# A change to a kernel

A Trainium2 kernel in raw Bass. Each change is traced through the code before it is run; then its result is given, and at the end why.

## The inputs

The reference program's inputs, by name, type and shape:

~~~text
L0_attn_x: float32 [1, 2048, 512]
L0_attn_Wqk_w: float32 [128, 512]
L0_attn_Wqk_b: float32 [128]
L0_attn_Wv_w: float32 [64, 512]
L0_attn_Wv_b: float32 [64]
L0_attn_Wo_w: float32 [512, 64]
L0_attn_Wo_b: float32 [512]
L0_ffn_gate_w: float32 [8, 512]
L0_ffn_gate_b: float32 [8]
L0_ffn_expert_w: float32 [8, 512, 512]
L0_ffn_expert_b: float32 [8, 512]
L0_c: float32 [1, 512]
L0_wmod: float32 [512, 3072]
L1_attn_W_in: float32 [2048, 512]
L1_attn_conv_w: float32 [1024, 4]
L1_attn_conv_b: float32 [1024]
L1_attn_Wx: float32 [64, 1024]
L1_attn_dt_ln_w: float32 [32]
L1_attn_b_ln_w: float32 [16]
L1_attn_c_ln_w: float32 [16]
L1_attn_Wdt: float32 [1024, 32]
L1_attn_dt_bias: float32 [1024]
L1_attn_A: float32 [1024, 16]
L1_attn_D_param: float32 [1024]
L1_attn_W_out: float32 [512, 1024]
L1_ffn_up: float32 [16, 32, 128]
L1_ffn_down: float32 [16, 128, 32]
L1_ffn_perm: int32 [512]
L1_c: float32 [1, 512]
L1_wmod: float32 [512, 3072]
~~~

## The kernel

This version passes the check below. Parts that the changes do not touch are left out, as marked.

~~~python
from contextlib import ExitStack
import concourse.bass as bass
from concourse import mybir
F32 = mybir.dt.float32
BF16 = mybir.dt.bfloat16
U32 = mybir.dt.uint32
I32 = mybir.dt.int32
ALU = mybir.AluOpType
ACT = mybir.ActivationFunctionType
AX = mybir.AxisListType
P = 128
T = 2048
D = 512
KT = D // P
W = 512
NCH = T // W
HEADS, E = 8, 8
PARTS = 3
PAIRS = PARTS * PARTS
QROWS = PAIRS * E
PAD = slice(64, 96)
EXPERTS = 8
LN_EPS = 1e-5
SHIFT_A, SCALE_A, GATE_A, SHIFT_B, SCALE_B, GATE_B = range(6)
# ... lines 25 to 40 left out
    def sem(name):
        made = ctx.enter_context(nc.semaphore(prefix + "_" + name))
        if used is not None:
            used.append(made)
        return made
    return sem
class LayerNorm:
    def __init__(self, nc, ctx, prefix, consts, psum, stat_bank, x, centred, scale, shift):
        sb, sem = sb_alloc(ctx, nc), sem_alloc(ctx, nc, prefix, consts.used)
        self.nc, self.c, self.x, self.centred = nc, consts, x, centred
# ... lines 51 to 53 left out
        self.rstd = sb(prefix + "_rstd", [P, NCH, W // P])
# ... lines 55 to 57 left out
        (self.mean_done, self.centred_done, self.square_done, self.sd_set, self.var_done, self.sd_done, self.turn_done, self.rstd_done, self.spread_done,
         self.norm_done, self.h_done) = (sem(n) for n in (
             "mean_done centred_done square_done sd_set var_done sd_done turn_done rstd_done spread_done norm_done h_done").split())
# ... lines 61 to 70 left out
    def centre(self, dve, i):
        nc, sl = self.nc, slice(i * W, (i + 1) * W)
        dve.wait_ge(self.mean_done, i + 1)
        nc.vector.tensor_tensor(self.centred[:, :, sl], self.x[:, :, sl], self.ps_mean[i].unsqueeze(1).to_broadcast([P, KT, W]),
                                ALU.subtract).then_inc(self.centred_done, 1)
    def squares(self, act, i):
        nc = self.nc
        act.wait_ge(self.centred_done, i + 1)
        nc.scalar.activation(self.square[:, i], self.centred[:, :, i * W:(i + 1) * W], ACT.Square).then_inc(self.square_done, 1)
    def variance(self, pe):
# ... lines 81 to 85 left out
        last.then_inc(self.var_done, 1)
    def clear(self, dve):
        self.nc.vector.memset(self.sd[:], 0.0).then_inc(self.sd_set, 1)
    def deviation(self, act):
        act.wait_ge(self.var_done, 1)
        act.wait_ge(self.sd_set, 1)
        for i in range(NCH):
            r = slice(32 * i, 32 * i + 1)
            self.nc.scalar.activation(self.sd[r, :], self.ps_var[r, :], ACT.Sqrt, bias=self.c.ln_eps[r, 0:1]).then_inc(self.sd_done, 1)
    def turn(self, pe):
        pe.wait_ge(self.sd_done, NCH)
# ... lines 97 to 99 left out
    def inverse(self, dve):
        dve.wait_ge(self.turn_done, 1)
        turned = self.ps_sd.rearrange("p (t i c) -> p i t c", i=NCH, c=32)
        self.nc.vector.reciprocal(self.rstd[:], turned[:, :, :, 0]).then_inc(self.rstd_done, 1)
    def spread(self, pe, i):
        nc = self.nc
        pe.wait_ge(self.rstd_done, 1)
        for t in range(W // P):
            last = nc.tensor.matmul(self.ps_mean[i][:, t * P:(t + 1) * P], self.rstd[:, i, t:t + 1].to_broadcast([P, P]),
                                    self.c.ident[:], start=True, stop=True)
        last.then_inc(self.spread_done, 1)
    def normalise(self, dve, i):
        nc, sl = self.nc, slice(i * W, (i + 1) * W)
        dve.wait_ge(self.spread_done, i + 1)
        nc.vector.tensor_tensor(self.centred[:, :, sl], self.centred[:, :, sl], self.ps_mean[i].unsqueeze(1).to_broadcast([P, KT, W]),
                                ALU.mult).then_inc(self.norm_done, 1)
    def modulate(self, act, i):
        nc = self.nc
        act.wait_ge(self.norm_done, i + 1)
        for k in range(KT):
            last = nc.scalar.activation(self.h[:, i % 2, k, :], self.centred[:, k, i * W:(i + 1) * W], ACT.Identity,
                                        bias=self.shift[:, k:k + 1], scale=self.scale[:, k:k + 1])
        last.then_inc(self.h_done, 1)
class Consts:
    pass
class Modulation:
    def __init__(self, nc, ctx, layer, d, g, wmod, psum, bank):
        sb, sem = sb_alloc(ctx, nc), sem_alloc(ctx, nc, f"mod{layer}", g.used)
# ... lines 128 to 160 left out
    def rows(self, act):
# ... lines 162 to 174 left out
    def finish(self, dve):
# ... lines 176 to 183 left out
        nc.vector.tensor_scalar(scales, scales, 1.0, None, ALU.add).then_inc(step, 1)
        nc.vector.tensor_scalar(self.sign[:], gates, 0.0, 2.0, ALU.is_ge, ALU.mult).then_inc(step, 1)
        nc.vector.scalar_tensor_tensor(self.mag[:], gates, -1.0, gates, ALU.mult, ALU.max).then_inc(step, 1)
# ... lines 187 to 189 left out
        nc.vector.tensor_scalar(self.sign[:], self.sign[:], -1.0, None, ALU.add).then_inc(step, 1)
        dve.wait_ge(step, 7)
        nc.vector.tensor_tensor(gates, self.sign[:], self.mag[:], ALU.mult).then_inc(step, 1)
def qkv(nc, d, g, scratch):
    with ExitStack() as ctx:
        sb, sem = sb_alloc(ctx, nc), sem_alloc(ctx, nc, "qkv", g.used)
# ... lines 196 to 213 left out
        split = sem("split")
# ... lines 215 to 220 left out
        def _(sp):
# ... lines 222 to 235 left out
            for i in range(NCH):
                sp.wait_ge(split, (i + 1) * SPLITS)
# ... lines 238 to 242 left out
            for a in range(PARTS):
                rows = slice(a * PARTS * E, (a + 1) * PARTS * E)
                sp.dma_start(g.q0[rows, :], scratch.parts[a, 0:E, :].unsqueeze(0).to_broadcast([PARTS, E, T])).then_inc(first_in, 16)
                sp.dma_start(g.k0[rows, :], scratch.parts[:, HEADS * E:HEADS * E + E, :]).then_inc(first_in, 16)
            sp.wait_ge(first_in, 2 * PARTS * 16)
        @block.tensor
        def _(pe):
# ... lines 250 to 262 left out
            for i in range(NCH):
                h = ln.h[:, i % 2]
                pe.wait_ge(ln.h_done, i + 1)
# ... lines 266 to 278 left out
            pe.wait_ge(ln.norm_done, NCH)
# ... lines 280 to 282 left out
        def _(dve):
# ... lines 284 to 290 left out
            def split_parts(i):
# ... lines 292 to 295 left out
                if i >= 1:
                    dve.wait_ge(split, i * SPLITS)
                nc.vector.tensor_copy(parts[:, b, 0, :], qk[:, b]).then_inc(split, 1)
                dve.wait_ge(split, i * SPLITS + 1)
                nc.vector.tensor_tensor(rest[:], qk[:, b], parts[:, b, 0, :], ALU.subtract).then_inc(split, 1)
                dve.wait_ge(split, i * SPLITS + 2)
                nc.vector.tensor_copy(parts[:, b, 1, :], rest[:]).then_inc(split, 1)
                dve.wait_ge(split, i * SPLITS + 3)
                nc.vector.tensor_tensor(rest[:], rest[:], parts[:, b, 1, :], ALU.subtract).then_inc(split, 1)
                dve.wait_ge(split, i * SPLITS + 4)
                nc.vector.tensor_copy(parts[:, b, 2, :], rest[:]).then_inc(split, 1)
# ... lines 307 to 320 left out
        def _(act):
            def out(i):
                act.wait_ge(qk_done, i + 1)
                if i >= 2:
                    act.wait_ge(split, (i - 1) * SPLITS)
# ... lines 326 to 335 left out
            mods[0].rows(act)
            act.wait_ge(mods[0].step, mods[0].STEPS)
            act.wait_ge(weights_in, 64)
            for i in range(NCH):
                if i >= 2:
                    act.wait_ge(v_done, i - 1)
                ln.modulate(act, i)
# ... lines 343 to 345 left out
            mods[1].rows(act)
def attention(nc, d, g, scratch):
# ... lines 348 to 356 left out
    FIRST_MAXES = 2 * FIRST
# ... lines 358 to 360 left out
    with ExitStack() as ctx:
        sb, sem = sb_alloc(ctx, nc), sem_alloc(ctx, nc, "att")
# ... lines 363 to 444 left out
        def _(pe):
            def max_scores(count):
                for _ in range(min(count, FIRST_MAXES + (HEADS - 1) * MAXES - len(max_issued))):
# ... lines 448 to 455 left out
                    rows = slice(0, PAD.stop if n < FIRST_MAXES else QROWS)
                    if n >= MB:
                        pe.wait_ge(max_done, n - MB + 1)
                    nc.tensor.matmul(ps_m[n % MB], q[rows, tile[m // QC]], k[rows, chunk[m % QC]],
# ... lines 460 to 494 left out
                    scores(hh, kt, 1)
                    max_scores(QC - 3)
                    if kt == 0 and before is not None:
                        weighted(*before)
                    if kt > 0:
                        weighted(hh, b, kt - 1)
                    max_scores(2)
                return hh, b, KTILES - 1
            for t in range(FIRST):
                copied_scores(t)
                max_scores(2)
            max_scores(AHEAD)
            pe.wait_ge(v_ones, 2)
            before = None
            for hh in range(HEADS):
                before = head(hh, hh % 2, before)
            weighted(*before)
        @block.scalar
        def _(act):
            act.sem_inc(exp_done, 2)
            act.sem_inc(o_out, 2)
            act.sem_inc(pv_done, RING)
            def out(hh, b, c):
                act.wait_ge(pv_done, (hh + 1) * UNITS + RING)
                act.wait_ge(o_stored[b], c * (2 * QC * 16))
                nc.scalar.copy(osb[:, b, :], ps_o).then_inc(o_out, 1)
            def head(hh, before=None):
                for u in range(UNITS):
                    act.wait_ge(scored, FIRST + hh * UNITS + u + 1)
                    act.wait_ge(pv_done, hh * UNITS + u + 1)
                    nc.scalar.activation(probs[:, u % RING, :].rearrange("p (j t) -> p j t", j=2), ps_s[u % 2],
                                         ACT.Exp).then_inc(exp_done, 1)
                    if u == 1 and before is not None:
                        out(*before)
            for t in range(FIRST):
                act.wait_ge(scored, t + 1)
                if t >= RING:
                    act.wait_ge(max_done, 2 * (t - RING + 1))
                nc.scalar.copy(probs[:, t % RING, :].rearrange("p (j t) -> p j t", j=2), ps_s[t % 2]).then_inc(exp_done, 1)
            before = None
            for hh in range(HEADS):
                head(hh, before)
                before = hh, hh % 2, hh // 2
            out(*before)
        @block.vector
        def _(dve):
            nc.vector.memset(negpart[:], 0.0)
            def row_max(hm):
                columns = QC if hm else 2
                first = FIRST_MAXES + (hm - 1) * MAXES if hm else 0
                for m in range(KTILES * columns):
                    n = first + m
                    dve.wait_ge(max_scored, n + 1)
                    if hm:
                        nc.vector.tensor_reduce(rowmax[:, m:m + 1], ps_m[n % MB], AX.X, ALU.max).then_inc(max_done, 1)
                    else:
                        dve.wait_ge(exp_done, m // 2 + 3)
                        nc.vector.tensor_tensor_scan(running[:, m], ps_m[n % MB], probs[:, m // 2 % RING, m % 2 * W:(m % 2 + 1) * W],
                                                     LOWEST, ALU.max, ALU.max).then_inc(max_done, 1)
                dve.wait_ge(max_done, first + KTILES * columns)
                found = rowmax[:] if hm else running[:, :, W - 1]
                nc.vector.tensor_reduce(negmax[:], found.rearrange("p (t c) -> p t c", c=columns),
                                        AX.X, ALU.max, negate=True).then_inc(neg_step, 1)
                dve.wait_ge(neg_step, hm * NEG + 1)
                nc.vector.tensor_copy(negpart[:, 0, 0:KTILES], negmax[:]).then_inc(neg_step, 1)
                dve.wait_ge(neg_step, hm * NEG + 2)
                nc.vector.tensor_tensor(negmax[:], negmax[:], negpart[:, 0, 0:KTILES], ALU.subtract).then_inc(neg_step, 1)
                dve.wait_ge(neg_step, hm * NEG + 3)
                nc.vector.tensor_copy(negpart[:, 1, 0:KTILES], negmax[:]).then_inc(neg_step, 1)
                dve.wait_ge(neg_step, hm * NEG + 4)
                dve.wait_ge(neg_stored, hm * 64)
                nc.vector.transpose(negturn[:].rearrange("p s c -> p (s c)"),
                                    negpart[:].rearrange("p s c -> p (s c)")).then_inc(neg_step, 1)
            for hm in range(HEADS):
                row_max(hm)
            dve.wait_ge(sums_moved, 16)
            nc.vector.reciprocal(rec[:], sums[:]).then_inc(rec_done, 1)
def experts(nc, d, g, scratch):
    TT = T // P
    TILES = TT + EXPERTS - 1
# ... lines 575 to 580 stand in the diff
        wo = sb("moe_wo", [HEADS * E + 1, D])
        wos = sb("moe_wo_gated", [FILLED, D])
        wg = sb("moe_wg", [P, KT, EXPERTS])
        bg = sb("moe_bg", [P, EXPERTS])
        be = sb("moe_be", [EXPERTS, D])
        bes = sb("moe_be_gated", [EXPERTS, D])
        we = sb("moe_we", [P, EXPERTS, KT, D])
        order = sb("moe_order", [P, 2, P])
        first = sb("moe_first", [P, EXPERTS, TT])
        iota = sb("moe_iota", [P, EXPERTS])
        starts = sb("moe_starts", [P, TT])
        tiles = sb("moe_tiles", [P, TILES])
        rows = sb("moe_rows", [P, len(ROW), D])
        att = sb("moe_att", [FILLED, T])
        rec = sb("moe_rec", [HEADS * E, T])
        turned = rec[0:EXPERTS, :]
        x = sb("moe_x", [P, TT, D])
        h = sb("moe_h", [P, TT, D])
        back = h
        ht = sb("moe_ht", [P, 2, D])
        stat = sb("moe_stat", [P, TT, 6])
        meanvar = sb("moe_meanvar", [P, TT, 2])
        sd = sb("moe_sd", [P, TT])
        rstd = sb("moe_rstd", [P, TT])
        logit = sb("moe_logit", [P, TT, EXPERTS])
        top = sb("moe_top", [P, TT])
        chosen = sb("moe_chosen", [P, TT])
        onehot = sb("moe_onehot", [P, TT, EXPERTS])
        total = sb("moe_total", [P, EXPERTS, TT])
        upto = sb("moe_upto", [P, EXPERTS, TT])
        place = sb("moe_place", [P, EXPERTS, TT])
        count = sb("moe_count", [P, EXPERTS])
        ends = sb("moe_ends", [P, EXPERTS])
        base = sb("moe_base", [P, EXPERTS])
        past = sb("moe_past", [P, TILES, EXPERTS])
        owner = sb("moe_owner", [P, TILES])
        owner_int = sb("moe_owner_int", [P, TILES], I32)
        pos = sb("moe_pos", [P, TT])
        pos_int = sb("moe_pos_int", [P, TT], U32)
        zeros = sb("moe_zeros", [P, D])
        srt = sb("moe_sorted", [P, LOADS, D])
        y = sb("moe_y", [P, YSLOTS, D])
        x2t = sb("moe_x2t", [P, KT, W])
        psum = ctx.enter_context(nc.psum_tensor("moe_psum", [P, 8, W], F32))
        ps_rows = [psum[:, b, :] for b in (4, 5, 6, 7)]
        ps_a = [psum[:, b, :] for b in range(A_BANKS)]
        ps_gate = psum[:, 3, 0:TT * EXPERTS]
        ps_ht = [psum[:, b, :] for b in (4, 5)]
        ps_before, ps_total = psum[:, 6, 0:TT * EXPERTS], psum[:, 7, 0:TT * EXPERTS]
        ps_turn = [psum[0:EXPERTS, b, :] for b in range(NCH)]
        ps_bias = [psum[:, b, :] for b in (4, 5)]
        ps_st = [psum[:, b, :] for b in (0, 1)]
        ps_y = [psum[:, b, :] for b in (2, 3, 6)]
        ps_x2 = [psum[:, b, :] for b in (4, 5, 7)]
        weights_in, att_in, experts_in, zeros_set, zeroed = (sem(n) for n in (
# ... lines 636 to 643 stand in the diff
        scattered, st_mm, st_out, y_mm, y_done = (sem(n) for n in "scattered st_mm st_out y_mm y_done".split())
        srt_in = [sem(f"sorted{i}_in") for i in range(LOADS)]
        y_stored = [sem(f"y{i}_stored") for i in range(YSLOTS)]
        back_in = [sem(f"back{i}_in") for i in range(BACKS)]
        x2_done, x2_mm, x2_out, x2_stored = (sem(n) for n in "x2_done x2_mm x2_out x2_stored".split())
        block = ctx.enter_context(nc.Block())
        xdst = scratch.x2.rearrange("(k p) t -> p k t", p=P)
        CONSTS = ((wo, "wo"), (be, "be"), (order, "order"), (first, "first"), (iota, "iota"), (starts, "starts"), (tiles, "tiles"))
        @block.sync
        def _(sp):
            sp.dma_start(att[0:HEADS * E, :], scratch.num).then_inc(att_in, 16)
            sp.dma_start(rec[:], scratch.rec.unsqueeze(1).to_broadcast([HEADS, E, T])).then_inc(att_in, 16)
            sp.dma_start(wg[:], d["wg"].rearrange("(k p) m -> p k m", p=P)).then_inc(weights_in, 16)
            sp.dma_start(bg[:], d["bg"].to_broadcast([P, EXPERTS])).then_inc(weights_in, 16)
            for dst, name in CONSTS:
                sp.dma_start(dst[:], d[name]).then_inc(weights_in, 16)
            for i in range(NCH):
                if i >= 2:
                    sp.wait_ge(x_in[i % 2], 16 * (i // 2))
                sp.dma_start(x[:, i * TT // NCH:(i + 1) * TT // NCH], d["xt"][i * W:(i + 1) * W, :].rearrange("(t p) f -> p t f", p=P)).then_inc(x_in[i % 2], 16)
            for b in range(2):
                sp.wait_ge(x_in[b], 16 * NCH // 2)
            sp.wait_ge(zeros_set, 1)
            sp.dma_start(scratch.sorted_h.rearrange("(j p) f -> p j f", p=P), zeros[:].unsqueeze(1).to_broadcast([P, TILES, D])).then_inc(zeroed, 16)
            for e in range(EXPERTS):
                sp.dma_start(we[:, e], d["we"][e].rearrange("(k p) m -> p k m", p=P)).then_inc(experts_in, 16)
            sp.wait_ge(scattered, 16 * TT)
            for j in range(TILES):
                if j >= LOADS:
                    sp.wait_ge(st_mm, j - LOADS + 1)
                sp.dma_start(srt[:, j % LOADS], scratch.sorted_h[j * P:(j + 1) * P, :]).then_inc(srt_in[j % LOADS], 16)
            for i in range(NCH):
                sp.wait_ge(x2_out, (i + 1) * TT // NCH)
                sp.dma_start(xdst[:, :, i * W:(i + 1) * W], x2t[:]).then_inc(x2_stored, 16)
            sp.wait_ge(x2_stored, 16 * NCH)
# ... lines 679 to 688 stand in the diff
            pool.wait_ge(h_done, TT)
            for t in range(TT):
                pool.indirect_dma_start(scratch.sorted_h, bass.IndirectOffsetOnAxis(ap=pos_int[:, t:t + 1], axis=0), h[:, t], None).then_inc(scattered, 16)
            pool.wait_ge(scattered, 16 * TT)
            for s in range(YSLOTS):
                pool.wait_ge(y_stored[s], 16 * len(range(s, TILES, YSLOTS)))
            for t in range(TT):
                if t >= BACKS:
                    pool.wait_ge(back_in[t % BACKS], 16 * (t // BACKS))
                pool.indirect_dma_start(back[:, t], None, scratch.sorted_y, bass.IndirectOffsetOnAxis(ap=pos_int[:, t:t + 1], axis=0)
                                        ).then_inc(back_in[t % BACKS], 16)
        @block.tensor
        def _(pe):
            for i, which in enumerate(ROW):
                for k in range(KT):
                    last = nc.tensor.matmul(ps_rows[i][:, k * P:(k + 1) * P], g.mod[:, 0, which, k:k + 1].to_broadcast([P, P]), g.ident[:],
                                            start=True, stop=True)
                last.then_inc(rows_mm, 1)
            pe.wait_ge(weights_in, 16 * (len(CONSTS) + 2))
            pe.wait_ge(gated, 2)
            pe.wait_ge(ones_set, 3)
            pe.wait_ge(rows_out, len(ROW))
            for n in range(TT + LAG + 1):
                if n < TT:
                    if n % (TT // NCH) == 0:
                        pe.wait_ge(att_ready, n // (TT // NCH) + 1)
                    if n >= A_BANKS:
                        pe.wait_ge(x1_done, n - A_BANKS + 1)
                    nc.tensor.matmul(ps_a[n % A_BANKS], att[:, n * P:(n + 1) * P], wos[:], start=True, stop=True).then_inc(att_mm, 1)
                t = n - LAG
                if 0 <= t < TT:
                    pe.wait_ge(h_done, t + 1)
                    if t >= 2:
                        pe.wait_ge(ht_out, t - 1)
                    for k in range(KT):
                        last = nc.tensor.transpose(ps_ht[t % 2][:, k * P:(k + 1) * P], h[:, t, k * P:(k + 1) * P], g.ident[:])
                    last.then_inc(ht_mm, 1)
                t = n - LAG - 1
                if 0 <= t < TT:
                    pe.wait_ge(ht_out, t + 1)
                    out = ps_gate[:, t * EXPERTS:(t + 1) * EXPERTS]
                    for k in range(KT):
                        last = nc.tensor.matmul(out, ht[:, t % 2, k * P:(k + 1) * P], wg[:, k, :], start=(k == 0), stop=(k == KT - 1))
                    last.then_inc(gate_mm, 1)
            pe.wait_ge(chosen_done, 1)
            flat = onehot[:].rearrange("p t e -> p (t e)")
            nc.tensor.matmul(ps_before, order[:, 0], flat, start=True, stop=True)
            nc.tensor.matmul(ps_total, order[:, 1], flat, start=True, stop=True).then_inc(count_mm, 1)
            for i in range(NCH):
                for t in range(TT // NCH):
                    last = nc.tensor.transpose(ps_turn[i][:, t * P:(t + 1) * P], onehot[:, i * TT // NCH + t, :], g.ident[:])
                last.then_inc(turn_mm, 1)
            for t in range(TT):
                if t % (TT // NCH) == 0:
                    pe.wait_ge(turned_out, t // (TT // NCH) + 1)
                if t >= 2:
                    pe.wait_ge(biased, t - 1)
                nc.tensor.matmul(ps_bias[t % 2], turned[:, t * P:(t + 1) * P], bes[:], start=True, stop=True).then_inc(bias_mm, 1)
            pe.wait_ge(owner_done, 1)
            pe.wait_ge(experts_in, 16 * EXPERTS)
            def turn(j):
                pe.wait_ge(srt_in[j % LOADS], 16 * (j // LOADS + 1))
                if j >= 2:
                    pe.wait_ge(st_out, j - 1)
                for k in range(KT):
                    last = nc.tensor.transpose(ps_st[j % 2][:, k * P:(k + 1) * P], srt[:, j % LOADS, k * P:(k + 1) * P], g.ident[:])
                last.then_inc(st_mm, 1)
            turn(0)
            for j in range(TILES):
                expert = pe.value_load(owner_int[0:1, j:j + 1], min_val=0, max_val=EXPERTS - 1)
                if j + 1 < TILES:
                    turn(j + 1)
                pe.wait_ge(st_out, j + 1)
                if j >= YSLOTS:
                    pe.wait_ge(y_done, j - YSLOTS + 1)
                for k in range(KT):
                    last = nc.tensor.matmul(ps_y[j % YSLOTS], ht[:, j % 2, k * P:(k + 1) * P],
                                            we[:, bass.ds(expert, 1), k, :].rearrange("p o m -> p (o m)"), start=(k == 0), stop=(k == KT - 1))
                last.then_inc(y_mm, 1)
            for t in range(TT):
                pe.wait_ge(x2_done, t + 1)
                if t >= len(ps_x2):
                    pe.wait_ge(x2_out, t - len(ps_x2) + 1)
                for k in range(KT):
                    last = nc.tensor.transpose(ps_x2[t % len(ps_x2)][:, k * P:(k + 1) * P], x[:, t, k * P:(k + 1) * P], g.ident[:])
                last.then_inc(x2_mm, 1)
        @block.scalar
        def _(act):
            for i in range(len(ROW)):
                act.wait_ge(rows_mm, i + 1)
                nc.scalar.copy(rows[:, i], ps_rows[i]).then_inc(rows_out, 1)
            for n in range(TT + 4):
                if n < TT:
                    act.wait_ge(var_done, n + 1)
                    nc.scalar.activation(sd[:, n:n + 1], meanvar[:, n, 1:2], ACT.Sqrt, bias=g.ln_eps[:, 0:1]).then_inc(sd_done, 1)
                t = n - 4
                if t >= 0:
                    act.wait_ge(ht_mm, t + 1)
                    if t >= 2:
                        act.wait_ge(gate_mm, t - 1)
                    nc.scalar.copy(ht[:, t % 2], ps_ht[t % 2]).then_inc(ht_out, 1)
            for i in range(NCH):
                act.wait_ge(turn_mm, i + 1)
                nc.scalar.copy(turned[:, i * W:(i + 1) * W], ps_turn[i]).then_inc(turned_out, 1)
            def store(j):
                act.wait_ge(y_done, j + 1)
                act.dma_start(scratch.sorted_y[j * P:(j + 1) * P, :], y[:, j % YSLOTS]).then_inc(y_stored[j % YSLOTS], 16)
            for j in range(TILES):
                act.wait_ge(st_mm, j + 1)
                act.wait_ge(gate_mm, TT)
                if j >= 2:
                    act.wait_ge(y_mm, j - 1)
                nc.scalar.copy(ht[:, j % 2], ps_st[j % 2]).then_inc(st_out, 1)
                if j >= 3:
                    store(j - 3)
            for j in range(TILES - 3, TILES):
                store(j)
            for t in range(TT):
                act.wait_ge(x2_mm, t + 1)
                if t >= TT // NCH and t % (TT // NCH) == 0:
                    act.wait_ge(x2_stored, 16 * (t // (TT // NCH)))
                at = t % (TT // NCH) * P
                nc.scalar.copy(x2t[:, :, at:at + P], ps_x2[t % len(ps_x2)].rearrange("p (k t) -> p k t", k=KT)).then_inc(x2_out, 1)
        @block.vector
        def _(dve):
            nc.vector.memset(zeros[:], 0.0).then_inc(zeros_set, 1)
            for filled in (att, wos):
                nc.vector.memset(filled[HEADS * E:, :], 0.0).then_inc(ones_set, 1)
            dve.wait_ge(ones_set, 2)
            nc.vector.memset(att[HEADS * E:HEADS * E + 1, :], 1.0).then_inc(ones_set, 1)
            dve.wait_ge(weights_in, 16 * (len(CONSTS) + 2))
            dve.wait_ge(rows_out, len(ROW))
            nc.vector.tensor_tensor(wos[0:HEADS * E + 1], wo[:], rows[0:HEADS * E + 1, ROW[GATE_A]], ALU.mult).then_inc(gated, 1)
            nc.vector.tensor_tensor(bes[:], be[:], rows[0:EXPERTS, ROW[GATE_B]], ALU.mult).then_inc(gated, 1)
            dve.wait_ge(att_in, 32)
            for i in range(NCH):
                sl = slice(i * W, (i + 1) * W)
                nc.vector.scalar_tensor_tensor(att[0:HEADS * E, sl], att[0:HEADS * E, sl], float((HEADS * E) ** -0.5), rec[:, sl],
                                               ALU.mult, ALU.mult).then_inc(att_ready, 1)
            def residual(t):
                if t % (TT // NCH) == 0:
                    i = t // (TT // NCH)
                    dve.wait_ge(x_in[i % 2], 16 * (i // 2 + 1))
                dve.wait_ge(att_mm, t + 1)
                nc.vector.tensor_tensor(x[:, t], x[:, t], ps_a[t % A_BANKS], ALU.add).then_inc(x1_done, 1)
            def statistics(t):
                dve.wait_ge(x1_done, t + 1)
                nc.vector.bn_stats(stat[:, t], x[:, t]).then_inc(stat_done, 1)
            def variance(t):
                dve.wait_ge(stat_done, t + 1)
                nc.vector.bn_aggr(meanvar[:, t], stat[:, t]).then_inc(var_done, 1)
            def inverse(t):
                dve.wait_ge(sd_done, t + 1)
# ... lines 842 to 848 stand in the diff
                if n < TT:
                    residual(n)
                if 0 <= n - 1 < TT:
                    variance(n - 1)
                if 0 <= n - 2 < TT:
# ... lines 854 to 859 stand in the diff
            each = [P, TT, EXPERTS]
            dve.wait_ge(gate_mm, TT)
            step(nc.vector.tensor_tensor(logit[:], ps_gate.rearrange("p (t e) -> p t e", e=EXPERTS), bg[:].unsqueeze(1).to_broadcast(each), ALU.add), pick, 1)
            step(nc.vector.tensor_reduce(top[:], logit[:], AX.X, ALU.max), pick, 2)
            step(nc.vector.tensor_tensor(logit[:], logit[:], top[:].unsqueeze(2).to_broadcast(each), ALU.is_equal), pick, 3)
            step(nc.vector.scalar_tensor_tensor(logit[:], logit[:], -float(EXPERTS), iota[:].unsqueeze(1).to_broadcast(each), ALU.mult, ALU.add), pick, 4)
            step(nc.vector.tensor_reduce(chosen[:], logit[:], AX.X, ALU.min), pick, 5)
            step(nc.vector.tensor_scalar(chosen[:], chosen[:], float(EXPERTS), float(EXPERTS - 1), ALU.add, ALU.min), pick, 6)
            nc.vector.tensor_tensor(onehot[:], iota[:].unsqueeze(1).to_broadcast(each), chosen[:].unsqueeze(2).to_broadcast(each),
                                    ALU.is_equal).then_inc(chosen_done, 1)
            dve.wait_ge(count_mm, 1)
            by_expert = [P, EXPERTS, TT]
            step(nc.vector.tensor_copy(total[:], ps_total.rearrange("p (t e) -> p e t", e=EXPERTS)), place_step, 1)
            step(nc.vector.tensor_tensor_scan(upto[:].rearrange("p e t -> p (e t)"), first[:].rearrange("p e t -> p (e t)"),
                                              total[:].rearrange("p e t -> p (e t)"), 0.0, ALU.mult, ALU.add), place_step, 2)
            step(nc.vector.tensor_tensor(place[:], upto[:, :, TT - 1:TT].to_broadcast(by_expert), starts[:].unsqueeze(1).to_broadcast(by_expert),
                                         ALU.is_gt), place_step, 3)
            step(nc.vector.tensor_reduce(count[:], place[:], AX.X, ALU.add), place_step, 4)
            step(nc.vector.tensor_tensor_scan(ends[:], order[:, 1, 0:EXPERTS], count[:], 0.0, ALU.mult, ALU.add), place_step, 5)
            wide = [P, TILES, EXPERTS]
            step(nc.vector.tensor_tensor(past[:], ends[:].unsqueeze(1).to_broadcast(wide), tiles[:].unsqueeze(2).to_broadcast(wide), ALU.is_le), place_step, 6)
            step(nc.vector.tensor_reduce(owner[:], past[:], AX.X, ALU.add), place_step, 7)
            step(nc.vector.tensor_scalar(owner[:], owner[:], float(EXPERTS - 1), None, ALU.min), place_step, 8)
            nc.vector.tensor_copy(owner_int[:], owner[:]).then_inc(owner_done, 1)
            step(nc.vector.tensor_tensor(base[:], ends[:], count[:], ALU.subtract), place_step, 9)
            step(nc.vector.tensor_tensor(upto[:], upto[:], total[:], ALU.subtract), place_step, 10)
            step(nc.vector.scalar_tensor_tensor(upto[:], base[:].unsqueeze(2).to_broadcast(by_expert), float(P), upto[:], ALU.mult, ALU.add), place_step, 11)
            by_tile = logit
            step(nc.vector.tensor_tensor(by_tile[:], upto[:].rearrange("p e t -> p t e"), ps_before.rearrange("p (t e) -> p t e", e=EXPERTS), ALU.add), place_step, 12)
            step(nc.vector.tensor_tensor(by_tile[:], by_tile[:], onehot[:], ALU.mult), place_step, 13)
            step(nc.vector.tensor_reduce(pos[:], by_tile[:], AX.X, ALU.add), place_step, 14)
            nc.vector.tensor_copy(pos_int[:], pos[:]).then_inc(place_done, 1)
            for t in range(TT):
                dve.wait_ge(bias_mm, t + 1)
                nc.vector.tensor_tensor(x[:, t], x[:, t], ps_bias[t % 2], ALU.add).then_inc(biased, 1)
            for j in range(TILES):
                dve.wait_ge(y_mm, j + 1)
                if j >= YSLOTS:
                    dve.wait_ge(y_stored[j % YSLOTS], 16 * (j // YSLOTS))
                nc.vector.tensor_tensor(y[:, j % YSLOTS], ps_y[j % YSLOTS], rows[:, ROW[GATE_B]], ALU.mult).then_inc(y_done, 1)
            dve.wait_ge(biased, TT)
            for t in range(TT):
                dve.wait_ge(back_in[t % BACKS], 16 * (t // BACKS + 1))
                nc.vector.tensor_tensor(x[:, t], x[:, t], back[:, t], ALU.add).then_inc(x2_done, 1)
def state_space(nc, d, g, scratch):
    ROWS = RANK + 2 * NST
    ST = SW // P
    GROUPS = NST // NG
    J = P // 32
    UNITS = DT * GROUPS
    STEP_EXP = J * GROUPS
    HALF = DT // 2
    with ExitStack() as ctx:
        sb, sem = sb_alloc(ctx, nc), sem_alloc(ctx, nc, "ssm")
        win = sb("ssm_win", [P, KT, 2 * DI])
        wout = sb("ssm_wout", [P, DT, D])
        wx = sb("ssm_wx", [P, DT, ROWS])
        wdt = sb("ssm_wdt", [RANK, DI])
        convw = sb("ssm_convw", [P, DT, TAPS])
        convb = sb("ssm_convb", [P, DT])
        dtb = sb("ssm_dtb", [P, DT])
        amat = sb("ssm_a", [P, DT, GROUPS, J])
        dpar = sb("ssm_d", [P, DT])
        lnw = sb("ssm_lnw", [ROWS, 1])
        group = sb("ssm_group", [ROWS, 3])
        select = sb("ssm_select", [P, 32])
        conv = sb("ssm_conv", [P, DT, TAPS, P])
        x = sb("ssm_x", [P, KT, SW])
        xres = sb("ssm_xres", [P, KT, SW])
        logv = sb("ssm_logv", [P, ST])
        rstd = sb("ssm_rstd", [P, ST])
        h = sb("ssm_h", [P, 2, KT, SW])
        halo = sb("ssm_halo", [P, DT, TAPS - 1])
        upre = sb("ssm_upre", [P, 2, SW + TAPS - 1])
        u = sb("ssm_u", [P, 2, DT, SW])
        gate = sb("ssm_gate", [P, DT, SW])
        proj = sb("ssm_proj", [ROWS, SW])
        rms = sb("ssm_rms", [P, ST, 3])
        rwide = sb("ssm_rwide", [P, ST, ROWS])
        normed = sb("ssm_normed", [ROWS, SW])
# ... lines 940 to 955 left out
        (weights_in, win_in, diag_done, zeroed, x_in, mean_done, centred_done, square_done, var_done, logv_done, rstd_done, bcast_done,
         norm_done, h_done, halo_in, halo_saved, proj_done, upre_out, conv_done, conv_out, u_done, wx_done, proj_out, stat_done, rlog_done,
         rms_done, rwide_done, rb_done, normed_done, bc_stored, wdt_done, abs_done, expneg_done, soft_done, relu_done,
         delta_done, du_done, drive_stored, decay_done, input_done, scan_done, carry_done, read_done, sum_done, skip_done, summed, yraw_done,
         gate_mm, gate_out, gate_done, ygate_done, out_mm, x3_done, x3_stored, xres_in) = (sem(n) for n in (
             "weights_in win_in diag_done zeroed x_in mean_done centred_done square_done var_done logv_done rstd_done bcast_done "
             "norm_done h_done halo_in halo_saved proj_done upre_out conv_done conv_out u_done wx_done proj_out stat_done rlog_done "
             "rms_done rwide_done rb_done normed_done bc_stored wdt_done abs_done expneg_done soft_done relu_done "
             "delta_done du_done drive_stored decay_done input_done scan_done carry_done read_done sum_done skip_done summed yraw_done "
             "gate_mm gate_out gate_done ygate_done out_mm x3_done x3_stored xres_in").split())
# ... lines 966 to 995 left out
        def _(sp):
            def load_x(c):
                sp.wait_ge(h_done, c)
# ... lines 999 to 1059 left out
        def _(pool):
# ... lines 1061 to 1063 left out
            for t in range(DT):
                for k in range(TAPS):
                    nc.gpsimd.tensor_scalar(conv[:, t, k, :], g.ident[:], convw[:, t, k:k + 1], 0.0, ALU.mult, ALU.add).then_inc(diag_done, 1)
            def drive_input(c, t):
# ... lines 1068 to 1072 left out
                nc.gpsimd.tensor_tensor(du[:, s % 2], delta[:, t, :], u[:, c % 2, t, :], ALU.mult).then_inc(du_done, 1)
            def gate_y(c, part):
# ... lines 1075 to 1077 left out
                nc.gpsimd.tensor_tensor(y[:, c % 2, sl], y[:, c % 2, sl], gate[:, sl], ALU.mult).then_inc(ygate_done, 1)
            drive_input(0, 0)
            drive_input(0, 1)
            for c in range(SCH):
                for q in range(UNITS):
# ... lines 1083 to 1091 left out
                    nc.gpsimd.tensor_tensor(scan[:, Q % SLOTS], scan[:, Q % SLOTS],
                                            bc[:, c % 2, 1, gr, :].unsqueeze(1).to_broadcast([P, J, SW]), ALU.mult).then_inc(read_done, 1)
# ... lines 1094 to 1101 left out
        def _(pe):
# ... lines 1103 to 1109 left out
            def var(c):
# ... lines 1111 to 1115 left out
                last.then_inc(var_done, 1)
            def bcast(c):
                pe.wait_ge(rstd_done, c + 1)
                for t in range(ST):
                    last = nc.tensor.matmul(ps_n[:, t * P:(t + 1) * P], rstd[:, t:t + 1].to_broadcast([P, P]), g.ident[:],
                                            start=True, stop=True)
                last.then_inc(bcast_done, 1)
            def project(c, i):
                if i == 0:
                    pe.wait_ge(h_done, c + 1)
# ... lines 1126 to 1141 left out
            def rows(c):
# ... lines 1143 to 1146 left out
            def mean_square(c):
# ... lines 1148 to 1150 left out
                last.then_inc(stat_done, 1)
# ... lines 1152 to 1167 left out
            def gate_project(c, i):
# ... lines 1169 to 1175 left out
                last.then_inc(gate_mm, 1)
# ... lines 1177 to 1215 left out
            rows(0)
# ... lines 1217 to 1222 left out
            for c in range(SCH):
                for q in range(UNITS):
                    if c + 1 < SCH:
# ... lines 1226 to 1229 left out
                        if q == WX:
                            rows(c + 1)
# ... lines 1232 to 1253 left out
        def _(act):
            def squares(c):
                act.wait_ge(centred_done, c + 1)
                if c >= 2:
                    act.wait_ge(gate_mm, (c - 1) * DT)
                nc.scalar.activation(h[:, c % 2], x[:], ACT.Square).then_inc(square_done, 1)
            def inverse_sd(c):
                act.wait_ge(var_done, c + 1)
                nc.scalar.activation(logv[:], ps_v[:, 0:ST], ACT.Ln, bias=g.ln_eps[:, 0:1]).then_inc(logv_done, 1)
                act.wait_ge(logv_done, c + 1)
                nc.scalar.activation(rstd[:], logv[:], ACT.Exp, scale=-0.5).then_inc(rstd_done, 1)
            def modulate(c):
                act.wait_ge(norm_done, c + 1)
                for k in range(KT):
                    last = nc.scalar.activation(h[:, c % 2, k, :], x[:, k, :], ACT.Identity, bias=shift[:, k:k + 1], scale=scale[:, k:k + 1])
                last.then_inc(h_done, 1)
# ... lines 1270 to 1293 left out
            def inverse_rms(c):
                act.wait_ge(stat_done, c + 1)
# ... lines 1296 to 1318 left out
            def copy_gate(c, i):
                act.wait_ge(gate_mm, c * DT + i + 1)
# ... lines 1321 to 1344 left out
            def norm_chunk(c):
                squares(c)
                inverse_sd(c)
                modulate(c)
# ... lines 1349 to 1364 left out
            for c in range(SCH):
                for q in range(UNITS):
# ... lines 1367 to 1390 left out
                    if c + 2 < SCH:
# ... lines 1392 to 1395 left out
                        if q == H_OUT:
                            modulate(c + 2)
# ... lines 1398 to 1400 left out
        def _(dve):
            def centre(c):
                dve.wait_ge(mean_done, c + 1)
                nc.vector.tensor_tensor(x[:], x[:], ps_n.unsqueeze(1).to_broadcast([P, KT, SW]), ALU.subtract).then_inc(centred_done, 1)
            def normalise(c):
                dve.wait_ge(bcast_done, c + 1)
                nc.vector.tensor_tensor(x[:], x[:], ps_n.unsqueeze(1).to_broadcast([P, KT, SW]), ALU.mult).then_inc(norm_done, 1)
# ... lines 1408 to 1423 left out
            def rms_norm(c):
                dve.wait_ge(rb_done, c + 1)
                nc.vector.scalar_tensor_tensor(normed[:], proj[:], lnw[:, 0:1], ps_n[0:ROWS, :], ALU.mult, ALU.mult).then_inc(normed_done, 1)
            def step_sizes(c, batch):
# ... lines 1428 to 1430 left out
                nc.vector.tensor_tensor(delta[:, t0:t1], delta[:, t0:t1], soft_of(batch), ALU.add).then_inc(delta_done, 1)
            def unit(c, q):
# ... lines 1433 to 1440 left out
                nc.vector.tensor_tensor(scan[:, Q % SLOTS], rep[:, s % 2, 1],
                                        bc[:, c % 2, 0, gr, :].unsqueeze(1).to_broadcast([P, J, SW]), ALU.mult).then_inc(input_done, 1)
# ... lines 1443 to 1445 left out
                for j in range(J):
                    dve.wait_ge(decay_done, Q * J + j + 1)
                    nc.vector.tensor_tensor_scan(scan[:, Q % SLOTS, j, :], decay[:, Q % SLOTS, j, :], scan[:, Q % SLOTS, j, :],
                                                 state[:, t, gr, j:j + 1], ALU.mult, ALU.add).then_inc(scan_done, 1)
            def residual(c, m):
# ... lines 1451 to 1453 left out
                nc.vector.scalar_tensor_tensor(xres[:, m, :], ps_c[m % 2], gates[:, m:m + 1], xres[:, m, :], ALU.mult, ALU.add).then_inc(x3_done, 1)
# ... lines 1455 to 1499 left out
def permuted_mlp(nc, d, g, scratch, out):
    MODS = (SCALE_B, SHIFT_B, GATE_B)
    QUAD = 4
    UPS, HIDS = 3, 2
    with ExitStack() as ctx:
        sb, sem = sb_alloc(ctx, nc), sem_alloc(ctx, nc, "mlp")
        perm = sb("mlp_perm", [P, KT], U32)
        rows = sb("mlp_rows", [P, NCH, KT], U32)
        x = sb("mlp_x", [P, KT, T])
        centred = sb("mlp_centred", [P, KT, T])
# ... lines 1510 to 1518 left out
        ln = LayerNorm(nc, ctx, "ln4", g, psum, 4, x, centred, scale, shift)
# ... lines 1520 to 1535 left out
        def _(pool):
# ... lines 1537 to 1544 left out
            for i in range(NCH):
                for k in range(KT):
                    pool.wait_ge(y_done, i * KT + k + 1)
                    pool.indirect_dma_start(out, bass.IndirectOffsetOnAxis(ap=rows[:, i, k:k + 1], axis=0), y[:, i % 2, k, :], None
# ... lines 1549 to 1552 left out
        def _(pe):
# ... lines 1554 to 1562 left out
            for q in range(QUADS + 1):
                if q < QUADS:
                    i, k = q // KT, q % KT
                    pe.wait_ge(ln.h_done, i + 1)
# ... lines 1567 to 1571 left out
                if q >= 1:
                    last_q = q - 1
                    pe.wait_ge(hid_done, q * QUAD)
                    pe.wait_ge(ln.norm_done, NCH)
# ... lines 1576 to 1583 left out
        def _(act):
# ... lines 1585 to 1588 left out
            ln.modulate(act, 0)
            for q in range(QUADS):
                i, k = q // KT, q % KT
                if k == 1 and i + 1 < NCH:
                    if i >= 1:
                        act.wait_ge(up_done, i * MH)
                    ln.modulate(act, i + 1)
# ... lines 1596 to 1602 left out
        def _(dve):
# ... lines 1604 to 1609 left out
            for i in range(NCH):
                nc.vector.tensor_scalar(rows[:, i, :], perm[:], float(i * D), None, ALU.add).then_inc(rows_done, 1)
# ... lines 1612 to 1621 left out
            for q in range(QUADS):
# ... lines 1623 to 1626 left out
                nc.vector.scalar_tensor_tensor(y[:, i % 2, k, :], ps_y[q % len(ps_y)], modp[:, k, 2:3], x[:, k, i * W:(i + 1) * W],
                                               ALU.mult, ALU.add).then_inc(y_done, 1)
# ... lines 1629 to 1722 left out
~~~

## The check

Each version is built for the chip and then run in the instruction-level simulator with its race detector on. The run must end, and the outputs must be finite and agree with the reference within bounds. A version can fail by a data race, a semaphore race, a deadlock, NaN or inf, wrong values, a read of memory that it has not written, or a refusal by the build. The simulator fills memory that was never written with NaN and refuses most reads of bytes that still belong to an earlier tile. The race detector takes semaphore waits and drains, with what follows from them, as order. Queue order serves between TensorE's matmuls and transposes, except in the row-tile case below; on another engine it does not order a compute instruction's write after an earlier compute instruction's read, whatever the distance. It also counts as data races, when nothing orders them, two engines on one PSUM bank and 32-partition quadrant, reads included; two matmuls from different row tiles of one tiling mode into one bank and quadrant; and two Pool instructions in which different Q7 cores both read or both write the same 16 partitions, the cores being counted from each operand's start partition. A wait on an engine's compute instruction covers its earlier compute instructions. Most reads of SBUF or PSUM bytes last written under another tensor's name are refused, padding included.

## Change 1, to the kernel above

~~~diff
--- before.py
+++ after.py
@@ -575,6 +575,7 @@
     A_BANKS, LAG = 3, 7
     LOADS, YSLOTS, BACKS = 4, 3, 4
     ROW = {w: i for i, w in enumerate((GATE_A, SCALE_B, SHIFT_B, GATE_B))}
+    DVE_TILES = range(1, TT, 4)
     FILLED = 96
     with ExitStack() as ctx:
         sb, sem = sb_alloc(ctx, nc), sem_alloc(ctx, nc, "moe")
@@ -636,8 +637,8 @@
             "weights_in", "att_in", "experts_in", "zeros_set", "zeroed"))
         x_in = [sem("x_even_in"), sem("x_odd_in")]
         rows_mm, rows_out, gated, ones_set, att_ready = (sem(n) for n in ("rows_mm", "rows_out", "gated", "ones_set", "att_ready"))
-        att_mm, x1_done, stat_done, var_done, sd_done, rstd_done, norm_done, scaled, h_done, ht_mm, ht_out, gate_mm = (sem(n) for n in (
-            "att_mm x1_done stat_done var_done sd_done rstd_done norm_done scaled h_done ht_mm ht_out gate_mm").split())
+        att_mm, x1_done, stat_done, var_done, sd_done, rstd_done, norm_done, scaled, centred, h_done, ht_mm, ht_out, gate_mm = (sem(n) for n in (
+            "att_mm x1_done stat_done var_done sd_done rstd_done norm_done scaled centred h_done ht_mm ht_out gate_mm").split())
         pick, chosen_done, count_mm, place_step, place_done, owner_done = (sem(n) for n in (
             "pick chosen_done count_mm place_step place_done owner_done").split())
         turn_mm, turned_out, bias_mm, biased = (sem(n) for n in "turn_mm turned_out bias_mm biased".split())
@@ -679,10 +680,16 @@
         @block.gpsimd
         def _(pool):
             pool.wait_ge(rows_out, len(ROW))
+            modulated = 0
             for t in range(TT):
                 pool.wait_ge(norm_done, t + 1)
+                if t in DVE_TILES:
+                    pool.wait_ge(h_done, t)
+                    pool.sem_inc(h_done, 1)
+                    continue
                 nc.gpsimd.tensor_tensor(h[:, t], h[:, t], rows[:, ROW[SCALE_B]], ALU.mult).then_inc(scaled, 1)
-                pool.wait_ge(scaled, t + 1)
+                modulated += 1
+                pool.wait_ge(scaled, modulated)
                 nc.gpsimd.tensor_tensor(h[:, t], h[:, t], rows[:, ROW[SHIFT_B]], ALU.add).then_inc(h_done, 1)
             pool.wait_ge(zeroed, 16)
             pool.wait_ge(place_done, 1)
@@ -842,7 +849,14 @@
                 nc.vector.reciprocal(rstd[:, t:t + 1], sd[:, t:t + 1]).then_inc(rstd_done, 1)
             def normalise(t):
                 dve.wait_ge(rstd_done, t + 1)
-                nc.vector.tensor_scalar(h[:, t], x[:, t], meanvar[:, t, 0:1], rstd[:, t:t + 1], ALU.subtract, ALU.mult).then_inc(norm_done, 1)
+                if t in DVE_TILES:
+                    nc.vector.scalar_tensor_tensor(h[:, t], x[:, t], meanvar[:, t, 0:1], rows[:, ROW[SCALE_B]],
+                                                   ALU.subtract, ALU.mult).then_inc(centred, 1)
+                else:
+                    nc.vector.tensor_scalar(h[:, t], x[:, t], meanvar[:, t, 0:1], rstd[:, t:t + 1], ALU.subtract, ALU.mult).then_inc(norm_done, 1)
+            def modulate(t):
+                dve.wait_ge(centred, DVE_TILES.index(t) + 1)
+                nc.vector.scalar_tensor_tensor(h[:, t], h[:, t], rstd[:, t:t + 1], rows[:, ROW[SHIFT_B]], ALU.mult, ALU.add).then_inc(norm_done, 1)
             for n in range(TT + 3):
                 if 0 <= n - 2 < TT:
                     inverse(n - 2)
@@ -854,6 +868,8 @@
                     normalise(n - 2)
                 if n < TT:
                     statistics(n)
+                if n - 2 in DVE_TILES:
+                    modulate(n - 2)
             def step(instruction, semaphore, n):
                 instruction.then_inc(semaphore, 1)
                 dve.wait_ge(semaphore, n)
~~~

### Trace

**Step 1. The diff, hunk by hunk.**
- Constants: adds `DVE_TILES = range(1, TT, 4)`. With TT = 2048 // 128 = 16 this is tiles 1, 5, 9, 13.
- Semaphores: adds `centred` to the experts list, in matching places in the names and the string.
- Pool: for those four tiles the two multiply and add instructions become a wait on `h_done` and a `sem_inc`. The `scaled` wait now counts with `modulated`.
- Vector, `normalise`: for those tiles it writes `h[:, t]` from `x`, `meanvar` and `rows[SCALE_B]` and increments `centred`. A new `modulate` rewrites `h[:, t]` with `rstd` and `rows[SHIFT_B]` and increments `norm_done`.
- Vector loop: calls `modulate(n - 2)` after `statistics(n)`.

**Step 2. Names and the semaphore tuple.** The left side has 13 names and the string has 13 words, both with `centred` between `scaled` and `h_done`. `centred` is used only by Vector in this block, and the printed lines allocate no other `moe_centred`. The four semaphore lists that gain nothing bring the section to roughly 55, fewer than state_space's list, so the count is not strained. How semaphores are cleared between sections stands in lines left out.

**Step 3. Arithmetic.** The former result is ((x − mean) · rstd) · scale + shift. For tile 1 the first instruction is `scalar_tensor_tensor(h[:, t], x[:, t], meanvar[:, t, 0:1], rows[:, ROW[SCALE_B]], ALU.subtract, ALU.mult)`, which gives (x − mean) · scale. The second, with `rstd[:, t:t + 1]` and `rows[:, ROW[SHIFT_B]]`, gives that times rstd, plus shift. Only the rounding differs. Could rounding flip an expert choice? The change is a few fp32 units on four tiles, so a flip would need a near-tie between two logits, which is improbable but cannot be excluded from the code.

**Step 4. Operand legality.** Each new instruction has two [128, 512] fp32 SBUF tensors, a [128, 1] fp32 pointer scalar and an SBUF output, all starting at partition 0. The Trainium skill's page on VectorE describes a hang when two SBUF inputs start in different quadrants; here all start in quadrant 0, so it does not apply. The first input and output of `modulate` are the same bytes element for element; there is no shifted overlap, and the two-port copy hazard concerns partial overlap of single-source operations.

**Step 5. Who has written the new operands on Vector?** `rows` is filled by ScalarE copies with `then_inc(rows_out, 1)`. Vector passes `dve.wait_ge(rows_out, len(ROW))` before it computes `wos`, long before the tile loop, so SCALE_B and SHIFT_B are ready. `meanvar[:, 1]` and `rstd[:, 1]`: `normalise` keeps `dve.wait_ge(rstd_done, t + 1)`, and that reciprocal followed `sd_done`, whose ScalarE instruction had waited for `var_done`. This covers both statistics, and `x[:, 1]` through its earlier `x1_done`. `modulate` comes later in the same queue.

**Step 6. Vector against itself.** Is the read of `h[:, 1]` in `modulate` ordered after the write? Queue order alone would not serve, since the Trainium skill's VectorE page says a same-engine read after write needs a semaphore. `modulate(1)` waits for `centred` ≥ index(1) + 1 = 1; tile 5 waits for 2, tile 9 for 3, tile 13 for 4. Each is exactly the increment of its own `normalise`. That same wait orders the overwrite after the first write.

**Step 7. The loop and the order of `norm_done`.** `n - 2 in DVE_TILES` parses as (n − 2) in the range.
- n = 2: `normalise(0)` makes `norm_done` 1.
- n = 3: `normalise(1)` makes `centred` 1, `statistics(3)` runs, `modulate(1)` makes `norm_done` 2.
- n = 4: `normalise(2)` makes `norm_done` 3.
- n = 15: tile 13 goes the same way, making 14. n = 17: tile 15 makes 16.

Each tile increments once, in tile order, from one in-order engine, so `norm_done` ≥ t + 1 still means tile t is final on Vector's part.

**Step 8. Pool's semaphore work.** Tile 0: `scaled` 1, `modulated` 1, the add makes `h_done` 1. Tile 1: wait for `norm_done` ≥ 2, wait for `h_done` ≥ 1, then `pool.sem_inc(h_done, 1)` makes 2. Tile 2: `scaled` 2 against `modulated` 2, `h_done` 3. Tile 5 waits for `h_done` ≥ 5, which tiles 0 to 4 give. Tile 13 waits for 13. Tile 15: `scaled` 12 against 12, `h_done` 16.

Could the sequencer's increment overtake the add of the tile before? The skill's PSUM page warns that a sequencer instruction does not wait for engine work to complete. Here `pool.wait_ge(h_done, t)` closes that: the add of tile t − 1 must have completed. The next tile's add is issued only after the `sem_inc`, and the increments of `h_done` are thus totally ordered. No wait on it can be met by a different set.

**Step 9. Readers of `h[:, 1]`.** PE waits for `h_done` ≥ 2 before its transposes. The second increment is the `sem_inc`, which follows Pool's wait for `norm_done` ≥ 2, which Vector's final write of `h[:, 1]` made. The chain Vector, Pool, PE is complete. The scatter waits for `h_done` ≥ 16 on Pool, which contains all four tiles.

**Step 10. Later writes into the same bytes.** `back = h`, and the gathers overwrite `h[:, t]`. They come after `scattered` ≥ 256 and after `place_done`, which follows `gate_mm` ≥ 16 and thus every transpose. Vector's own reads of `h` in `modulate` precede the `norm_done` that Pool has waited for. No unordered write remains. `zeros`, `x` and `rstd` are not touched earlier than before.

**Step 11. Can a cycle appear?** Vector gains only a wait on `centred`, which its own earlier instruction makes. Pool gains a wait on its own earlier adds. PE at n = 8 needs `h_done` ≥ 2, hence Vector's iteration n = 3, which needs `sd_done` 2 and `att_mm` 4. PE issued those by n = 3, and ScalarE issues its first five square roots before its first wait on `ht_mm`. At that wait ScalarE needs PE at n = 7, which needs `x1_done` ≥ 5, reached in Vector's iteration 4 with `sd_done` 3. No Vector instruction in this loop waits for Pool. Later trips keep the same distances: PE at n = 15 handles t = 8 and needs `x1_done` ≥ 13, while ScalarE's square roots run four tiles ahead of its copies. The chain advances.

**Step 12. Weighing.** No fault was found. The riskiest new access is PE's transpose read of `h[:, 1]`, published through Pool's sequencer rather than by Vector. It is closed by `pool.wait_ge(norm_done, t + 1)`, with `pool.wait_ge(h_done, t)` ahead of `pool.sem_inc(h_done, 1)`. What remains open is a rounding flip in routing and the unprinted semaphore handling. The forecast is a pass.

Verdict before the run: it passes the check (chance of passing: 90 in 100).

### Result

The version passed the check.

## Why change 1 passed

A near version failed with a semaphore race:

~~~text
SemaphoreRace: PE (I-5428) waits for semaphore $182 moe_h_done >= 1, which can be met by Pool (I-5230) (incremented it to 1) and also by Pool (I-5232) (incremented it to 2): on hardware the wait may pass after either.
~~~

From that version to this one:

~~~diff
--- before.py
+++ after.py
@@ -576,5 +576,5 @@
     LOADS, YSLOTS, BACKS = 4, 3, 4
     ROW = {w: i for i, w in enumerate((GATE_A, SCALE_B, SHIFT_B, GATE_B))}
-    DVE_TILES = range(1, TT, 2)
+    DVE_TILES = range(1, TT, 4)
     FILLED = 96
     with ExitStack() as ctx:
@@ -685,4 +685,5 @@
                 pool.wait_ge(norm_done, t + 1)
                 if t in DVE_TILES:
+                    pool.wait_ge(h_done, t)
                     pool.sem_inc(h_done, 1)
                     continue
~~~

The delicate place is Pool's new branch. For tile 1 it issues `pool.sem_inc(h_done, 1)` while the `h_done` increment of tile 0 belongs to an engine instruction, the add with `rows[:, ROW[SHIFT_B]]`. Issue order does not complete that add: the skill page on PSUM says that the sequencer waits only for earlier instructions to be dispatched. `pool.wait_ge(h_done, t)` makes the add complete first, so `h_done` reaches t before it reaches t + 1.

The near version lacks that line. Its message says that PE's wait for `moe_h_done >= 1` can be met by I-5230 or by I-5232, both Pool. These are likely the add of tile 0 and the `sem_inc` of tile 1, and PE's wait is likely the one before the transposes of `h[:, 0]`. If the later increment counts first, PE could read `h[:, 0]` before its shift is added; that consequence is not run.

The stride of `DVE_TILES` also differs, but tile 1 belongs to both ranges, so the added wait is what removes this race. The deciding rule is in the message: one wait value must not be reachable by different sets of unordered increments.

Within Vector, `dve.wait_ge(centred, DVE_TILES.index(t) + 1)` orders the two writes of `h[:, t]`.

On a chip. No chip run of this version is shown, and a pass in the simulator leaves that open.

The trace in hindsight. Step 8 decided it: it asked whether the increment could overtake the previous add and closed that with `pool.wait_ge(h_done, t)`, the line missing from the near version.

Step 2 is false in "fewer than state_space's list": the experts section allocates 55 semaphores, and state_space's printed list also has 55 names. Step 11's "No Vector instruction in this loop waits for Pool" holds only for direct waits: `residual(8)` needs `att_mm` 9, which PE issues after its wait for `h_done` 1. The cycle check still stands.

The pass settles, for the check, step 3's doubt about a routing flip and step 2's about semaphore handling, which rested on left-out lines.

To carry over. When a sequencer `sem_inc` is put among engine-attached increments of the same counting semaphore, check that a wait for the previous engine increment's completion, or an explicit drain on the same engine, stands before it; otherwise a consumer's wait can be met by the wrong increment.
